# A change to a kernel

A Trainium2 kernel in Tile for eight cores. Each change is traced through the code before it is run; then its result is given, and at the end why.

## The inputs

From the reference program:

~~~python
kernel_name = 'mk_adaln_ffn_d1_seqx_r2_a36507'
~~~

The reference program's inputs, by name, type and shape, before any split over the cores:

~~~text
x: bfloat16 [4, 1024, 1024]
fside_BxSxS_0: bfloat16 [4, 1024, 1024]
cond_512: bfloat16 [4, 256]
L0_cond_w: bfloat16 [1024]
L0_cond_u: bfloat16 [1024]
L0_ffn_weight: bfloat16 [1024, 1024]
L0_ffn_bias: bfloat16 [1024]
~~~

## The kernel

This version passes the check below.

~~~python
from contextlib import ExitStack
from concourse import mybir, bass
from concourse.libnrt import PhysicalAddress, logical_to_physical_core_id, get_dma_mask_from_physical
from concourse.masks import make_identity
AF = mybir.ActivationFunctionType
OP = mybir.AluOpType
AX = mybir.AxisListType
ET = mybir.EngineType
BF = mybir.dt.bfloat16
F32 = mybir.dt.float32
CORES = ("core_a", "core_b", "hbm")
NB = 4
ORDER = """
c1 kca0 kcb0 eka0 cpe cw c2 ce cs ekb0 c3 cu wred wsg c7 wd
id0a0 ekva0 sd0a0 id0b0 ekvb0 sl2 wpe0 sd0b0 id10 wcp0 c4 sl0 wpe1 euk0 sd10 kc1
in00 kc2 wcp1 eukve0 c5 in10 c6 sn00 ent ek1 sn10 cde0 euk1 eukvo0 wbc ek2
ekm1 ekv2 euk2 cdo0 eukve1 ekv1 id01 lne0 eukvo2 id11 sd01 xb00 lno0 rqe0 cne0 xb10
sd11 rqo0 cno0 eukvo1 nme0 aek2 in01 nmo0 eukve2 in11 a2a0 sn01 tabS cde1 id02 sig0
cdo1 id12 g00 in02 sn11 sig1 g10 f0a0 sig2 sd02 f1a0 sig3 sd12 f0b0 tabE o00
f1b0 lne1 snd00 sn02 lno1 cne1 rqe1 nme1 cno1 xb02 rqo1 in12 nmo1 xb12 sl3 cde2
a2a1 sn12 cdo2 lne2 xb13 o10 lno2 g01 cne2 snd10 xb01 rqo2 cno2 kc3 rqe2 g11
nmo2 f0a1 ek3 nme2 xb03 a2a2 f0b1 ekv3 aek3 o01 xb11 f1a1 id03 euk3 id13 snd01
g12 f1b1 g02 in03 sd03 in13 o11 eukvo3 f0a2 snd11 sd13 f0b2 eukve3 sn03 cde3 o02
cdo3 lne3 snd02 f1xa2 sn13 rqe3 cne3 lno3 rqo3 cno3 nme3 f1xb2 nmo3 f1ya2 a2a3 o1x2
f1yb2 snd1x2 o1y2 snd1y2 g03 g13 wm f0xa3 f0xb3 f0ya3 o0x3 f0yb3 snd0x3 f1xa3 o0y3 f1xb3
snd0y3 f1ya3 o1x3 f1yb3 snd1x3 o1y3 snd1y3
""".split()
ENGINE = """
wred:S wsg:V sl2:S wcp0:V c4:G sl0:S wcp1:S eukve0:V eukvo0:G ekv2:V eukve1:G ekv1:V
eukvo2:V xb00:G xb10:G eukvo1:G eukve2:G id02:V id12:V g00:V g10:G xb02:G xb12:G sl3:S
xb13:G g01:V xb01:V g11:G xb03:G ekv3:V xb11:G id03:V id13:V g12:V g02:G eukvo3:G
eukve3:G g03:V g13:V
"""
EUK = 'dass'
INJ_DVE = '23'
K4 = True
XPE = ''
LATE = '123'
WARM = 8
PD = ''
Q2 = '1'
E30 = 10686474581524.463
def input_shard_spec():
    return {
        "x": (None, CORES, None),
        "fside_BxSxS_0": (None, None, CORES),
        "L0_cond_w": (CORES,),
        "L0_cond_u": (CORES,),
        "L0_ffn_weight": (CORES, None),
    }
def kernel(tc, ins, outs):
    nc = tc.nc
    V, S, G, T, SP = nc.vector, nc.scalar, nc.gpsimd, nc.tensor, nc.sync
    x, kv, cond = ins["x"], ins["fside_BxSxS_0"], ins["cond_512"]
    w, u = ins["L0_cond_w"], ins["L0_cond_u"]
    wt, bias = ins["L0_ffn_weight"], ins["L0_ffn_bias"]
    out = outs[0]
    groups = [list(range(8))]
    with (
        tc.sbuf_pool(name="const", bufs=1) as cp,
        tc.sbuf_pool(name="work", bufs=2) as wp,
        tc.psum_pool(name="ptr", bufs=2) as ptr,
        tc.psum_pool(name="pu", bufs=2) as pu,
        tc.psum_pool(name="pf", bufs=2) as pf,
        tc.psum_pool(name="po", bufs=2) as po,
    ):
        wall = cp.tile([128, 8, 1024], BF, name="wall")
        arecv = [cp.tile([128, 8, 128], BF, name=f"arecv{b}") for b in range(NB)]
        quarters = {"2": Q2, "3": "01"}
        names = [
            [f"{h}{q}" for h in "01" for q in ("xy" if h in quarters.get(str(b), "") else " ")] for b in range(NB)
        ]
        names = [[nm.strip() for nm in ns] for ns in names]
        pieces = [
            [(512 * int(nm[0]) + 256 * (nm[1:] == "y"), 256 if nm[1:] else 512) for nm in ns] for ns in names
        ]
        orecv = [
            [cp.tile([128, 7, n], BF, name=f"orecv{b}_{lo}") for lo, n in pieces[b]] for b in range(NB)
        ]
        vts = [cp.tile([128, 2, n], BF, name=f"vt{i}") for i, n in enumerate((512, 512, 1024))]
        vt = [vts[0][:, :, :], vts[1][:, :, :], vts[2][:, :, 0:512], vts[2][:, :, 512:1024]]
        xt = [cp.tile([128, 8, 128], BF, name=f"xt{b}") for b in range(NB)]
        xrow = [cp.tile([128, 1024], BF, name=f"xrow{b}") for b in range(NB)]
        wsb = wp.tile([128, 1024], BF, name="wsb", tag="at")
        condr = cp.tile([NB, 256], BF, name="condr")
        wu = cp.tile([128, 2], BF, name="wu")
        biasb = cp.tile([128, 1024], BF, name="biasb")
        def load_xrow(b):
            SP.dma_start(out=xrow[b][:], in_=x[b])
        with tc.manual_schedule(engines={ET.SP, ET.Activation}):
            SP.dma_start(out=condr[:], in_=cond[:, :])
            for i, (lo, n) in enumerate(((0, 1), (1, 1), (2, 2))):
                SP.dma_start_transpose(out=vts[i][:], in_=kv[lo : lo + n].rearrange("b (m e) c -> (b m) (e c)", e=2))
            for b in range(NB):
                if str(b) not in XPE:
                    SP.dma_start_transpose(out=xt[b][:], in_=x[b])
            S.preload_act_table_set("natural_log_exp_and_others")
            S.dma_start(out=wu[:, 0:1], in_=w[:].rearrange("(c o) -> c o", o=1))
            S.dma_start(out=wu[:, 1:2], in_=u[:].rearrange("(c o) -> c o", o=1))
            S.dma_start(out=wsb[:], in_=wt[:, :])
            for b in map(int, XPE):
                load_xrow(b)
            SP.dma_start(out=biasb[:], in_=bias[:].rearrange("(o f) -> o f", o=1).broadcast_to([128, 1024]))
            for b in range(NB):
                if str(b) not in XPE + LATE:
                    load_xrow(b)
        pid = SP.partition_id()
        ident = cp.tile([128, 128], BF, name="ident")
        make_identity(nc, ident[:])
        def small(name, n=NB, p=128):
            return cp.tile([p, n], F32, name=name)
        ones, sums, sdiag = small("ones", 128, NB), small("sums", 1, NB), small("sdiag", NB, NB)
        tf, dec, dec2, fac, lnfac, cap, lnf, lna = (small(n) for n in ("tf", "dec", "dec2", "fac", "lnfac", "cap", "lnf", "lna"))
        half1, slackb, uf, eu, kcap, ew, e1, tiny, thirty, lnhalf, asum, al2 = (
            small(n, 1) for n in ("half1", "slackb", "uf", "eu", "kcap", "ew", "e1", "tiny", "thirty", "lnhalf", "asum", "al2")
        )
        diag = [cp.tile([128, 128], BF, name=f"diag{b}") for b in range(NB)]
        power = [ident, diag[0]] + [cp.tile([128, 128], BF, name=f"power{i}") for i in (2, 3) if K4]
        dec4 = small("dec4")
        sgn = wp.tile([128, 1024], BF, name="sgn", tag="euk")
        wdiag = cp.tile([128, 128], BF, name="wdiag")
        wmine = cp.tile([128, 1024], BF, name="wmine")
        dummy = cp.tile([128, 256], BF, name="dummy")
        xb = [[cp.tile([128, 512], F32, name=f"xb{b}{h}") for h in range(2)] for b in range(NB)]
        aek = {}
        for b in map(int, INJ_DVE):
            aek[b] = [cp.tile([128, 513], BF, name=f"aek{b}{e}") for e in range(2)]
            G.memset(aek[b][0][:, 512:513], 0.0)
            G.memset(aek[b][1][:, 0:1], 0.0)
        engine = {n: {"S": S, "V": V, "G": G}[e] for n, e in (p.split(":") for p in ENGINE.split())}
        st = [dict(v=vt[b]) for b in range(NB)]
        g = {}
        ops = {}
        with (
            tc.manual_schedule(engines={ET.Activation, ET.PE, ET.DVE, ET.Pool, ET.SP}),
            ExitStack() as stack,
        ):
            def ent():
                cc = g["cc"] = stack.enter_context(
                    tc.collective(
                        replica_groups=groups,
                        shared_outs=[wall[:]] + [t[:] for t in arecv] + [t[:] for ts in orecv for t in ts],
                        sems=1 + NB + sum(len(p) for p in pieces) + 3,
                    )
                )
                g["sw"], g["sa"], g["so"], g["loc"] = cc.sems[0], cc.sems[1 : 1 + NB], cc.sems[1 + NB : -3], cc.sems[-3:]
            sent = []
            def warm(n, pool=po, **kw):
                ps = pool.tile([128, 512], F32, **kw) if kw else pool.tile([128, 512], F32, name="pout")
                for _ in range(n):
                    T.matmul(ps[:, 0:256], dummy[:, 0:128], dummy[:], start=True, stop=True)
            def c1():
                V.tensor_reduce(sums[:], condr[:], AX.X, OP.add)
                V.tensor_scalar(sdiag[:], ident[0:NB, 0:NB], sums[:, 0:1], None, OP.mult)
            def cpe():
                g["pc"] = pu.tile([128, NB], F32, name="pc", tag="u")
                T.matmul(g["pc"][:], ones[:], sdiag[:], start=True, stop=True)
            def cw():
                S.activation(ew[:], wu[:, 0:1], AF.Exp)
                S.activation(e1[:], ew[:], AF.Exp, scale=-1.0, bias=lnhalf[:, 0:1])
            def c2():
                V.tensor_scalar(tf[:], g["pc"][:], -1.0, 80.0, OP.mult, OP.min)
            def ce():
                S.activation(tf[:], tf[:], AF.Exp)
            def c3():
                V.tensor_scalar(tf[:], tf[:], 1.0, None, OP.add)
                V.reciprocal(tf[:], tf[:])
                V.tensor_scalar(dec[:], tf[:], 1.0, e1[:, 0:1], OP.add, OP.mult)
                V.tensor_scalar(diag[0][:], ident[:], dec[:, 0:1], None, OP.mult)
                V.tensor_tensor(dec2[:], dec[:], dec[:], OP.mult)
                if K4:
                    V.tensor_scalar(power[2][:], ident[:], dec2[:, 0:1], None, OP.mult)
                    V.tensor_scalar(power[3][:], ident[:], dec2[:, 0:1], dec[:, 0:1], OP.mult, OP.mult)
                    V.tensor_tensor(dec4[:], dec2[:], dec2[:], OP.mult)
            def cs():
                V.tensor_copy(uf[:], wu[:, 1:2])
                V.tensor_scalar(slackb[:], uf[:], -1.0, 30.0, OP.mult, OP.add)
                V.tensor_scalar(kcap[:], slackb[:], 30.0, 88.0, OP.max, OP.min)
            def cu():
                S.activation(eu[:], uf[:], AF.Exp)
            def c4():
                eng = engine["c4"]
                eng.tensor_scalar(fac[:], tf[:], 0.2, 0.8, OP.mult, OP.add)
                eng.tensor_scalar(cap[:], fac[:], 1e8, None, OP.mult)
                for b in range(1, NB):
                    eng.tensor_scalar(diag[b][:], ident[:], dec[:, b : b + 1], None, OP.mult)
            def c7():
                S.activation(lnf[:], tf[:], AF.Ln, scale=0.5, bias=half1[:, 0:1])
            def c6():
                V.tensor_scalar(lna[:], lnf[:], ew[:, 0:1], None, OP.subtract)
            def c5():
                S.activation(lnfac[:], fac[:], AF.Ln)
            def wred():
                if engine["wred"] is S:
                    S.activation(wmine[:], wsb[:], AF.Abs, accum_out=asum[:, 0:1])
                else:
                    V.tensor_reduce(asum[:], wsb[:], AX.X, OP.add, apply_absolute_value=True)
            def wsg():
                engine["wsg"].tensor_scalar(sgn[:], wsb[:], 0.0, 0.5, OP.is_ge, OP.subtract)
            def wd():
                V.tensor_scalar(al2[:], asum[:], 2.0 / 1024.0, None, OP.mult)
                V.tensor_scalar(wdiag[:], ident[:], al2[:, 0:1], None, OP.mult)
            def wpe(h):
                g[h] = po.tile([128, 512], F32, name="pout")
                for i in range(4):
                    cb = h * 4 + i
                    T.matmul(g[h][:, i * 128 : (i + 1) * 128], sgn[:, cb * 128 : (cb + 1) * 128], wdiag[:], start=True, stop=True)
            def wcp(h):
                cols = slice(h * 512, (h + 1) * 512)
                if engine[f"wcp{h}"] is S:
                    S.activation(wmine[:, cols], g[h][:], AF.Copy)
                else:
                    V.tensor_copy(wmine[:, cols], g[h][:])
            def wbc():
                cc = g["cc"]
                inc = cc.remote_dma_broadcast_einops(wall[:], wmine[:], remote_sem=g["sw"], repeat="R p f -> S p R f")
                cc.wait_inc(g["sw"], inc, acquire=[wall[:]])
            def sig_t(b):
                pt = st[b]["sigt"] = ptr.tile([128, 8, 128], BF, name="pt")
                for j in range(8):
                    T.transpose(pt[:, j, :], xrow[b][:, j * 128 : (j + 1) * 128], ident[:])
            def sigmoid(b):
                S.activation(xt[b][:], st[b]["sigt"][:] if str(b) in XPE else xt[b][:], AF.Sigmoid)
            def kc0(h):
                kc = st[0][f"kc{h}"] = cp.tile([128, 2, 256], BF, name=f"kc0{h}")
                V.tensor_scalar(kc[:], vt[0][:, :, 256 * h : 256 * h + 256], 30.0, None, OP.min)
            def ek0(h):
                ek = st[0][f"ek{h}"] = cp.tile([128, 2, 256], BF, name=f"ek0{h}")
                S.activation(ek[:], st[0][f"kc{h}"][:], AF.Exp)
            def ekv0(h):
                if h == 0:
                    st[0]["ekv"] = wp.tile([128, 2, 512], BF, name="ekv", bufs=3)
                cols = slice(256 * h, 256 * h + 256)
                V.tensor_tensor(st[0]["ekv"][:, :, cols], st[0][f"ek{h}"][:], st[0]["v"][:, :, cols], OP.mult)
            def id00(h):
                ea, eb = st[0]["ek0"], st[0].get("ek1")
                up = st[0][f"ud0{h}"] = pu.tile([128, 512], F32, name="up", tag="u")
                cur = ea if h == 0 else eb
                T.matmul(up[:, 0:256], ident[:], cur[:, 0, :], start=True, stop=False)
                if h == 1:
                    T.matmul(up[:, 0:1], diag[0][:], ea[:, 1, 255:256], start=False, stop=False)
                T.matmul(up[:, 1:256], diag[0][:], cur[:, 1, 0:255], start=False, stop=True)
            def sd00(h):
                a2 = dec2[:, 0:1].broadcast_to([128, 256])
                if h == 0:
                    st[0]["rd0"] = wp.tile([128, 512], BF, name="rd0")
                res = st[0]["rd0"]
                cols = slice(256 * h, 256 * h + 256)
                V.tensor_tensor_scan(
                    res[:, cols], a2, st[0][f"ud0{h}"][:, 0:256], 0.0 if h == 0 else res[:, 255:256], OP.mult, OP.add
                )
            def id10():
                ea, eb = st[0]["ek0"], st[0]["ek1"]
                up = st[0]["ud1"] = pu.tile([128, 512], F32, name="up", tag="u")
                T.matmul(up[:, 0:256], ident[:], ea[:, 1, :], start=True, stop=False)
                T.matmul(up[:, 256:512], ident[:], eb[:, 1, :], start=False, stop=False)
                T.matmul(up[:, 0:255], diag[0][:], ea[:, 0, 1:256], start=False, stop=False)
                T.matmul(up[:, 255:511], diag[0][:], eb[:, 0, :], start=False, stop=True)
            def by4(t):
                return [t[:, r % 2, r // 2 :: 2] for r in range(4)]
            def mac(out_ap, i, src, start=False, stop=False):
                T.matmul(out_ap, power[i][:], src, start=start, stop=stop)
            def k4_id00(h):
                xs = by4(st[0][f"ek{h}"])
                up = st[0][f"ud0{h}"] = pu.tile([128, 512], F32, name="up", tag="u")
                mac(up[:, 0:128], 0, xs[0], start=True)
                if h == 1:
                    before = by4(st[0]["ek0"])
                    for i in (1, 2, 3):
                        mac(up[:, 0:1], i, before[4 - i][:, 127:128])
                for i in (1, 2, 3):
                    mac(up[:, 1:128], i, xs[4 - i][:, 0:127], stop=i == 3)
            def k4_sd00(h):
                if h == 0:
                    st[0]["rd0"] = wp.tile([128, 512], BF, name="rd0")
                res = st[0]["rd0"]
                V.tensor_tensor_scan(
                    res[:, 128 * h : 128 * h + 128],
                    dec4[:, 0:1].broadcast_to([128, 128]),
                    st[0][f"ud0{h}"][:, 0:128],
                    0.0 if h == 0 else res[:, 127:128],
                    OP.mult,
                    OP.add,
                )
            def k4_id10():
                xa, xc = by4(st[0]["ek0"]), by4(st[0]["ek1"])
                up = st[0]["ud1"] = pu.tile([128, 512], F32, name="up", tag="u")
                mac(up[:, 0:128], 0, xa[3], start=True)
                mac(up[:, 128:256], 0, xc[3])
                for i in (1, 2, 3):
                    mac(up[:, 0:127], i, xa[i - 1][:, 1:128])
                    mac(up[:, 127:255], i, xc[i - 1], stop=i == 3)
            def k4_inject(back):
                xs = by4(st[0]["ekv"])
                up = st[0][f"un{back}"] = pu.tile([128, 512], F32, name="up", tag="u")
                mac(up[:, 0:256], 0, xs[3 if back else 0], start=True)
                for i in (1, 2, 3):
                    if back:
                        mac(up[:, 0:255], i, xs[i - 1][:, 1:256], stop=i == 3)
                    else:
                        mac(up[:, 1:256], i, xs[4 - i][:, 0:255], stop=i == 3)
            def k4_scan(nm, back):
                res = st[0][f"r{nm}{back}"] = wp.tile([128, 512], BF, name=f"r{nm}{back}")
                step = -1 if back else 1
                V.tensor_tensor_scan(
                    res[:, 0:256][:, ::step],
                    dec4[:, 0:1].broadcast_to([128, 256]),
                    st[0][f"u{nm}{back}"][:, 0:256][:, ::step],
                    0.0,
                    OP.mult,
                    OP.add,
                )
            def k4_combine(nm, e):
                ctr = st[0]["euk"][:, e, :] if nm == "d" else st[0][f"eukv{e}"][:]
                ps = st[0][f"c{nm}{e}"] = pf.tile([128, 512], F32, name="ps", tag="f")
                mac(ps[:], 0, ctr, start=True)
                for r in (e, e + 2):
                    o = ps[:, r // 2 :: 2]
                    for i in (1, 2):
                        if nm == "n":
                            mac(o, abs(r - i), by4(st[0]["ekv"])[i])
                        else:
                            mac(o[:, 0:128], abs(r - i), by4(st[0]["ek0"])[i])
                            mac(o[:, 128:256], abs(r - i), by4(st[0]["ek1"])[i])
                    mac(o, r, st[0][f"r{nm}0"][:, 0:256])
                    mac(o, 3 - r, st[0][f"r{nm}1"][:, 0:256], stop=r == e + 2)
            def front_kc(b):
                st[b]["kc"] = wp.tile([128, 2, 512], BF, name="kc")
                V.tensor_scalar(st[b]["kc"][:], st[b]["v"][:], kcap[:, 0:1] if EUK[b] == "a" else 30.0, None, OP.min)
            def front_ek(b):
                st[b]["ek"] = st[b]["E"] = wp.tile([128, 2, 512], BF, name="E")
                S.activation(st[b]["ek"][:], st[b]["kc"][:], AF.Exp)
            def front_ekm(b):
                st[b]["ek"] = wp.tile([128, 2, 512], BF, name="ekm", bufs=1)
                V.tensor_scalar(st[b]["ek"][:], st[b]["E"][:], E30, None, OP.min)
            def front_aek(b):
                S.activation(aek[b][0][:, 0:512], st[b]["kc"][:, 0, :], AF.Exp, bias=lna[:, b : b + 1])
                S.activation(aek[b][1][:, 1:513], st[b]["kc"][:, 1, :], AF.Exp, bias=lna[:, b : b + 1])
            def front_ekv(b):
                st[b]["ekv"] = wp.tile([128, 2, 512], BF, name="ekv", bufs=3)
                engine[f"ekv{b}"].tensor_tensor(st[b]["ekv"][:], st[b]["ek"][:], st[b]["v"][:], OP.mult)
            def front_sl(b):
                st[b]["sl"] = wp.tile([128, 2, 512], F32, name="slack", bufs=2)
                if engine[f"sl{b}"] is V:
                    V.tensor_scalar(st[b]["sl"][:], st[b]["v"][:], uf[:, 0:1], 30.0, OP.add, OP.min)
                else:
                    S.activation(st[b]["sl"][:], st[b]["v"][:], AF.Relu, scale=-1.0, bias=slackb[:, 0:1])
            def front_euk(b):
                st[b]["euk"] = wp.tile([128, 2, 512], BF, name="euk", tag="euk")
                if EUK[b] == "a":
                    V.tensor_scalar(st[b]["euk"][:], st[b]["E"][:], eu[:, 0:1], E30, OP.mult, OP.min)
                elif engine[f"sl{b}"] is V:
                    S.activation(st[b]["euk"][:], st[b]["sl"][:], AF.Exp)
                else:
                    S.activation(st[b]["euk"][:], st[b]["sl"][:], AF.Exp, scale=-1.0, bias=thirty[:, 0:1])
            def front_eukv(b, e):
                st[b][f"eukv{e}"] = wp.tile([128, 512], BF, name=f"eukv{e}")
                engine[f"eukv{'eo'[e]}{b}"].tensor_tensor(st[b][f"eukv{e}"][:], st[b]["euk"][:, e, :], st[b]["v"][:, e, :], OP.mult)
            SRC = {"d": "ek", "n": "ekv"}
            def inject(b, nm, back):
                if b == 0 and (nm == "d" or K4):
                    return (k4_id10() if K4 else id10()) if nm == "d" else k4_inject(back)
                d, src = diag[b][:], st[b][SRC[nm]]
                if nm == "d" and b in aek:
                    up = st[b][f"u{nm}{back}"] = wp.tile([128, 512], BF, name=f"ub{back}")
                    eng = engine[f"id{back}{b}"]
                    if back:
                        eng.tensor_tensor(up[:], src[:, 1, :], aek[b][0][:, 1:513], OP.add)
                    else:
                        eng.tensor_tensor(up[:], src[:, 0, :], aek[b][1][:, 0:512], OP.add)
                    return
                up = pu.tile([128, 512], F32, name="up", tag="u")
                if not back:
                    T.matmul(up[:], ident[:], src[:, 0, :], start=True, stop=False)
                    T.matmul(up[:, 1:512], d, src[:, 1, 0:511], start=False, stop=True)
                else:
                    T.matmul(up[:], ident[:], src[:, 1, :], start=True, stop=False)
                    T.matmul(up[:, 0:511], d, src[:, 0, 1:512], start=False, stop=True)
                st[b][f"u{nm}{back}"] = up
            def scan(b, nm, back):
                if b == 0 and K4:
                    return k4_scan(nm, back)
                a2 = dec2[:, b : b + 1].broadcast_to([128, 512])
                up = st[b][f"u{nm}{back}"]
                res = wp.tile([128, 512], BF, name=f"r{nm}{back}")
                if not back:
                    V.tensor_tensor_scan(res[:], a2, up[:], 0.0, OP.mult, OP.add)
                else:
                    V.tensor_tensor_scan(res[:, ::-1], a2, up[:, ::-1], 0.0, OP.mult, OP.add)
                st[b][f"r{nm}{back}"] = res
            def combine(b, nm, e):
                if b == 0 and K4:
                    return k4_combine(nm, e)
                d = diag[b][:]
                ctr = st[b]["euk"][:, e, :] if nm == "d" else st[b][f"eukv{e}"][:]
                fe, bo = st[b][f"r{nm}0"], st[b][f"r{nm}1"]
                onto = nm == "d" and str(b) in PD
                if onto:
                    ps = st[b][f"pd{e}"]
                else:
                    ps = pf.tile([128, 512], F32, name="ps", tag="f")
                    T.matmul(ps[:], ident[:], ctr, start=True, stop=False)
                T.matmul(ps[:], d if e else ident[:], fe[:], start=False, stop=False, skip_group_check=onto)
                T.matmul(ps[:], ident[:] if e else d, bo[:], start=False, stop=True, skip_group_check=onto)
                st[b][f"c{nm}{e}"] = ps
            def centre(b, e):
                ps = st[b][f"pd{e}"] = pf.tile([128, 512], F32, name="ps", tag="f")
                src = st[b]["sl"][:, e, :]
                if engine[f"sl{b}"] is V:
                    S.activation(ps[:], src, AF.Exp)
                else:
                    S.activation(ps[:], src, AF.Exp, scale=-1.0, bias=thirty[:, 0:1])
            def ln(b, e):
                st[b][f"ln{e}"] = wp.tile([128, 512], F32, name=f"ln{e}", bufs=1)
                S.activation(st[b][f"ln{e}"][:], st[b][f"cd{e}"][:], AF.Ln, bias=tiny[:, 0:1])
            def rq(b, e):
                st[b][f"rq{e}"] = wp.tile([128, 512], BF, name=f"rq{e}")
                S.activation(st[b][f"rq{e}"][:], st[b][f"ln{e}"][:], AF.Exp, scale=-1.0, bias=lnfac[:, b : b + 1])
            def num(b, e):
                if "at" not in st[b]:
                    st[b]["at"] = wp.tile([128, 8, 128], BF, name="at", tag="at")
                atv = st[b]["at"][:].rearrange("c s q -> c (s q)").rearrange("c (m e) -> c e m", e=2)
                V.scalar_tensor_tensor(atv[:, e, :], st[b][f"rq{e}"][:], cap[:, b : b + 1], st[b][f"cn{e}"][:], OP.min, OP.mult)
            def a2a(b):
                cc, sa = g["cc"], g["sa"]
                inc = cc.remote_dma_broadcast_einops(arecv[b][:], st[b]["at"][:], remote_sem=sa[b], rearrange="R p S q -> S p R q")
                cc.wait_inc(sa[b], inc, acquire=[arecv[b][:]])
                if b == 0:
                    for c in map(int, LATE):
                        G.memset(xrow[c][0:1, 0:1], 0.0)
                        load_xrow(c)
            def xbias(b, h):
                cols = slice(h * 512, (h + 1) * 512)
                engine[f"xb{h}{b}"].tensor_tensor(xb[b][h][:], xrow[b][:, cols], biasb[:, cols], OP.add)
            def gate(b, h):
                st[b][f"am{h}"] = wp.tile([128, 4, 128], BF, name=f"am{h}")
                blk = slice(4 * h, 4 * h + 4)
                engine[f"g{h}{b}"].tensor_tensor(st[b][f"am{h}"][:], arecv[b][:, blk, :], xt[b][:, blk, :], OP.mult)
            def ffn(b, i, part):
                lo, n = pieces[b][i]
                if part == 0:
                    st[b][f"po{i}"] = po.tile([128, 512], F32, name="pout")
                for r in range(4 * part, 4 * part + 4):
                    T.matmul(
                        st[b][f"po{i}"][:, 0:n],
                        st[b][f"am{part}"][:, r % 4, :],
                        wall[:, lo // 128 : (lo + n) // 128, r * 128 : (r + 1) * 128],
                        start=r == 0,
                        stop=r == 7,
                    )
            def ffn_out(b, i):
                lo, n = pieces[b][i]
                h, c = lo // 512, lo % 512
                ob = st[b][f"ob{i}"] = cp.tile([128, n], BF, name=f"ob{b}_{i}")
                V.tensor_tensor(ob[:], st[b][f"po{i}"][:, 0:n], xb[b][h][:, c : c + n], OP.add)
            def send(b, i):
                lo, n = pieces[b][i]
                cc, so, loc = g["cc"], g["so"], g["loc"]
                k = len(sent)
                sem, ob, dst_t = so[sum(len(p) for p in pieces[:b]) + i], st[b][f"ob{i}"], orecv[b][i]
                for arm in tc.SwitchCoreId([ET.Pool], n=128):
                    rank = arm.logical % 8
                    base = arm.logical - rank
                    node = arm.node_id_4
                    if rank == 0:
                        inc = 0
                        for r in range(1, 8):
                            src = logical_to_physical_core_id(base + r, node)
                            inc += bin(get_dma_mask_from_physical(src, arm.pa.phys)).count("1")
                        cc.wait_entry_barrier(synchronizes=[])
                        cc.wait_inc(sem, inc, acquire=[dst_t[:]])
                    else:
                        dst = PhysicalAddress.from_phys(logical_to_physical_core_id(base, node), node_id=node)
                        mask = get_dma_mask_from_physical(arm.pa.phys, dst.phys)
                        if k >= 3:
                            settle(k - 3, mask)
                        cc.remote_dma(
                            dst_t[:, rank - 1, :],
                            ob[:],
                            remote_sem=sem,
                            pid=dst.pnc,
                            routing_id=dst.rid,
                            dma_engine_mask=mask,
                            local_sem=loc[k % 3],
                        )
                sent.append(ob)
                ov = out[b].rearrange("(r q) o -> q r o", q=128)[:, :, lo : lo + n]
                with tc.If(pid == 0):
                    SP.dma_start(out=ov[:, 0, :], in_=ob[:])
                    SP.dma_start(out=ov[:, 1:8, :], in_=dst_t[:])
            def settle(k, mask):
                g["cc"].wait_inc(g["loc"][k % 3], bin(mask).count("1"), block_collective=True)
            def settle_all():
                for arm in tc.SwitchCoreId([ET.Pool], n=128):
                    rank = arm.logical % 8
                    if rank:
                        dst = PhysicalAddress.from_phys(
                            logical_to_physical_core_id(arm.logical - rank, arm.node_id_4), node_id=arm.node_id_4
                        )
                        mask = get_dma_mask_from_physical(arm.pa.phys, dst.phys)
                        for k in range(len(sent) - 3, len(sent)):
                            settle(k, mask)
            for f in (c1, cpe, cw, c2, ce, c3, cs, cu, c4, c5, c6, c7, wred, wsg, wd, wbc, ent):
                ops[f.__name__] = f
            ops["wm"] = lambda: warm(WARM, pu, name="up", tag="u")
            ops["tabS"] = lambda: S.preload_act_table_set("sigmoid_and_others")
            ops["tabE"] = lambda: S.preload_act_table_set("natural_log_exp_and_others")
            def add(name, f, *args):
                ops[name] = lambda: f(*args)
            for h in range(2):
                add(f"wpe{h}", wpe, h)
                add(f"wcp{h}", wcp, h)
                for nm, f in (("kc", kc0), ("ek", ek0), ("ekv", ekv0), ("id0", k4_id00 if K4 else id00), ("sd0", k4_sd00 if K4 else sd00)):
                    add(f"{nm}{'ab'[h]}0", f, h)
            for b in range(NB):
                for nm, f in (
                    ("kc", front_kc), ("ek", front_ek), ("ekv", front_ekv),
                    ("ekm", front_ekm), ("aek", front_aek), ("sl", front_sl), ("euk", front_euk), ("X", sig_t), ("sig", sigmoid), ("a2a", a2a),
                ):
                    add(f"{nm}{b}", f, b)
                for h in range(2):
                    e = "eo"[h]
                    for nm in "dn":
                        add(f"i{nm}{h}{b}", inject, b, nm, h)
                        add(f"s{nm}{h}{b}", scan, b, nm, h)
                        add(f"c{nm}{e}{b}", combine, b, nm, h)
                    for nm, f in (("eukv", front_eukv), ("ln", ln), ("rq", rq), ("nm", num)):
                        add(f"{nm}{e}{b}", f, b, h)
                    for nm, f in (("g", gate), ("xb", xbias)):
                        add(f"{nm}{h}{b}", f, b, h)
                    add(f"pd{e}{b}", centre, b, h)
                for i, nm in enumerate(names[b]):
                    add(f"o{nm}{b}", ffn_out, b, i)
                    add(f"snd{nm}{b}", send, b, i)
                    add(f"f{nm}a{b}", ffn, b, i, 0)
                    add(f"f{nm}b{b}", ffn, b, i, 1)
            V.memset(dummy[:], 0.0)
            V.memset(lnhalf[:], -0.6931471805599453)
            V.memset(tiny[:], 1e-19)
            V.memset(half1[:], 0.5)
            V.memset(thirty[:], 30.0)
            V.memset(ones[:], 1.0)
            warm(14)
            for name in ORDER:
                ops[name]()
            settle_all()
~~~

## The check

Each version is built for the chip and then run in the instruction-level simulator with its race detector on. The run must end, and the outputs must be finite and agree with the reference within bounds. A version can fail by a data race, a semaphore race, a deadlock, NaN or inf, wrong values, a read of memory that it has not written, or a refusal by the build. The simulator fills memory that was never written with NaN and refuses most reads of bytes that still belong to an earlier tile. Tile gives a tile its slot at its first write; tiles of one tag take their slots in the order in which the code first writes them, while other ready work may be reordered; a deadlock over slots is found when the kernel is built.

## Change 1, to the kernel above

~~~diff
--- before.py
+++ after.py
@@ -11,32 +11,32 @@
 CORES = ("core_a", "core_b", "hbm")
 NB = 4
 ORDER = """
-c1 kca0 kcb0 eka0 cpe cw c2 ce cs ekb0 c3 cu wred wsg c7 wd
-id0a0 ekva0 sd0a0 id0b0 ekvb0 sl2 wpe0 sd0b0 id10 wcp0 c4 sl0 wpe1 euk0 sd10 kc1
-in00 kc2 wcp1 eukve0 c5 in10 c6 sn00 ent ek1 sn10 cde0 euk1 eukvo0 wbc ek2
-ekm1 ekv2 euk2 cdo0 eukve1 ekv1 id01 lne0 eukvo2 id11 sd01 xb00 lno0 rqe0 cne0 xb10
-sd11 rqo0 cno0 eukvo1 nme0 aek2 in01 nmo0 eukve2 in11 a2a0 sn01 tabS cde1 id02 sig0
-cdo1 id12 g00 in02 sn11 sig1 g10 f0a0 sig2 sd02 f1a0 sig3 sd12 f0b0 tabE o00
-f1b0 lne1 snd00 sn02 lno1 cne1 rqe1 nme1 cno1 xb02 rqo1 in12 nmo1 xb12 sl3 cde2
-a2a1 sn12 cdo2 lne2 xb13 o10 lno2 g01 cne2 snd10 xb01 rqo2 cno2 kc3 rqe2 g11
-nmo2 f0a1 ek3 nme2 xb03 a2a2 f0b1 ekv3 aek3 o01 xb11 f1a1 id03 euk3 id13 snd01
-g12 f1b1 g02 in03 sd03 in13 o11 eukvo3 f0a2 snd11 sd13 f0b2 eukve3 sn03 cde3 o02
-cdo3 lne3 snd02 f1xa2 sn13 rqe3 cne3 lno3 rqo3 cno3 nme3 f1xb2 nmo3 f1ya2 a2a3 o1x2
-f1yb2 snd1x2 o1y2 snd1y2 g03 g13 wm f0xa3 f0xb3 f0ya3 o0x3 f0yb3 snd0x3 f1xa3 o0y3 f1xb3
-snd0y3 f1ya3 o1x3 f1yb3 snd1x3 o1y3 snd1y3
+c1 kca0 cpe cw c2 kcb0 ce cs eka0 ekb0 c3 cu sl0 wsg wred id0a0
+ekva0 sd0a0 id0b0 ekvb0 euk0 wd id10 sd0b0 c4 wpe1 sd10 c7 wcp1 in00 c6 c5
+kc1 in10 eukve0 sn00 wpe0 kc2 ek1 ent sn10 wcp0 aek2 cde0 euk1 eukvo0 wbc eukve1
+cdo0 lne0 ekm1 ekv1 rqe0 eukvo1 id01 sl2 lno0 id11 sd01 rqo0 xb13 cne0 euk2 sd11
+xb03 cno0 ek2 nme0 eukve2 X3 nmo0 tabS in01 eukvo2 ekv2 a2a0 in11 sn01 sig2 cde1
+id02 sig0 id12 cdo1 g00 in02 sn11 sig3 g10 f0a0 sig1 sd02 f1a0 tabE sd12 f0b0
+xb00 lne1 o00 lno1 f1b0 xb01 rqo1 sn02 snd00 cne1 rqe1 nme1 cno1 xb12 sl3 nmo1
+in12 xb10 a2a1 sn12 euk3 cde2 cdo2 lne2 eukvo3 o10 lno2 xb02 cne2 snd10 rqo2 g01
+cno2 kc3 rqe2 nmo2 g11 f0a1 nme2 ek3 xb11 a2a2 ekv3 f0b1 aek3 o01 f1a1 id03
+id13 snd01 sd03 f1b1 g02 in03 o11 in13 sd13 snd11 f0a2 sn03 cde3 g12 sn13 f0b2
+lne3 rqe3 cdo3 o02 eukve3 f1xa2 snd02 lno3 cne3 rqo3 cno3 nme3 f1xb2 nmo3 f1ya2 a2a3
+o1x2 f1yb2 snd1x2 o1y2 snd1y2 g03 g13 wm f0xa3 f0xb3 f0ya3 o0x3 f0yb3 snd0x3 f1xa3 o0y3
+f1ya3 snd0y3 f1xb3 f1yb3 o1x3 o1y3 snd1x3 snd1y3
 """.split()
 ENGINE = """
-wred:S wsg:V sl2:S wcp0:V c4:G sl0:S wcp1:S eukve0:V eukvo0:G ekv2:V eukve1:G ekv1:V
-eukvo2:V xb00:G xb10:G eukvo1:G eukve2:G id02:V id12:V g00:V g10:G xb02:G xb12:G sl3:S
-xb13:G g01:V xb01:V g11:G xb03:G ekv3:V xb11:G id03:V id13:V g12:V g02:G eukvo3:G
-eukve3:G g03:V g13:V
+sl0:S wsg:V wred:S c4:G wcp1:S eukve0:G wcp0:V eukvo0:G eukve1:V ekv1:V eukvo1:G sl2:V
+xb13:G xb03:G eukve2:G eukvo2:G ekv2:V id02:G id12:V g00:V g10:G xb00:G xb01:G xb12:G
+sl3:S xb10:G eukvo3:G xb02:V g01:V g11:G xb11:G ekv3:V id03:V id13:V g02:G g12:G
+eukve3:V g03:V g13:V
 """
 EUK = 'dass'
 INJ_DVE = '23'
 K4 = True
-XPE = ''
-LATE = '123'
-WARM = 8
+XPE = '3'
+LATE = '012'
+WARM = 9
 PD = ''
 Q2 = '1'
 E30 = 10686474581524.463
~~~

### Trace

1. The diff, hunk by hunk.
- `ORDER`: a new issue order for the same operations plus `X3`. It touches tags `u`, `f`, `pout`, `euk`, `slack`, `at`, `kc`, `E`, `ekv`, `eukv*`, `r**`, `am*`.
- `ENGINE`: `sl2` S to V; `wcp` split unchanged; `eukve0` V to G; `eukvo2` V to G; `id02`, `id12` V to G; `xb02` G to V; `xb01` V to G; `g12` V to G; `eukve3` G to V, and a few others.
- `XPE='3'`: `xt[3]` is no longer loaded by a transposing DMA; `xrow[3]` is loaded early; `pt` in pool `ptr` comes into use.
- `LATE='012'`: `xrow[0]` is now loaded in `a2a0`, and `xrow[3]` is not.
- `WARM=9`: one more dummy matmul in `wm`.

2. New path of `xt[3]`. Is it written before it is read? `load_xrow(3)` runs in the `for b in map(int, XPE)` loop. `X3` calls `sig_t(3)` and stores `st[3]["sigt"]`; `sig3` comes later and writes `xt[3]` from it; `g03` and `g13` come last. The layout is `pt[p,j,q] = xrow[q,128j+p]`, which is the block layout that `gate` pairs with `arecv[:, r, :]` (128 channels of core r). The indices agree, and agree with how `ffn` pairs block r with `wall`.

3. Legality of `pt`. [128,8,128] bf16 is 2048 B per partition, one bank. Pools hold ptr 2 + pu 2 + pf 2 + po 2 = 8 banks, the full PSUM. The Trainium skill's PSUM page says transposes write the input dtype, and that several transposes packed in one bank are fine because nothing accumulates. Each writes 128 contiguous bf16 elements starting on a 4-byte boundary, so pairs fall on whole words. ScalarE may read bf16 there. Legal.

4. Late rows. Is any `xrow[0..2]` read before `a2a0` creates the load? `xb13` and `xb03` precede `a2a0` and read `xrow[3]`, loaded early. `xb00`, `xb01`, `xb12`, `xb10`, `xb02`, `xb11` all follow it. `G.memset(xrow[c][0:1, 0:1], 0.0)` precedes the SP load in program order, a tracked write-after-write. Rows 0 to 2 are loaded only there, since `XPE + LATE` excludes every b from the early loop. `o00` follows `xb00`, `o10` follows `xb10`, `o01` `xb01`, `o11` `xb11`, `o02` `xb02`, `o1x2` `xb12`.

5. Early chain. `cs` precedes `sl0` (`slackb`), `kc1` (`kcap`) and `sl2` (`uf`). `c3` precedes `id0a0` (`power`). `wred` precedes `wd`, `wd` precedes `wpe1`, `wpe0`. `c4` precedes `c5`; `c7` precedes `c6`, and `c6` precedes `aek2`. `aek2` now precedes `ek2`: does it need `ek2`? It reads `kc2` and `lna` only, both ready. `id02` comes after both `ek2` and `aek2`. Closed.

6. Tag `u`, two slots: pc, id0a0, id0b0, id10, in00, in10, id01, id11, in01, in11, in02, in12, in03, in13, wm. Check that each follows the reader of the tile two places back.
- id0b0 after c2; id10 after sd0a0; in00 after sd0b0; in10 after sd10; id01 after sn00; id11 after sn10.
- in01 after sd01; in11 after sd11; in02 after sn01; in12 after sn11; in03 after sn02; in13 after sn12; wm after sn03.
All hold in the new list, so there is no cycle here.

7. Tag `f`: cne0 after lne0, cno0 after lno0, cde1 after nme0, cdo1 after nmo0, cne1 after lne1, cno1 after lno1. Then cde2 after nme1 and cdo2 after nmo1 (`sl3 nmo1 ... cde2 cdo2`), cne2 after lne2, cno2 after lno2, cde3 after nme2, cdo3 after nmo2, cne3 after lne3, cno3 after lno3. All hold.

8. Tag `pout`: the first warm tile, wpe1, wpe0, then the ffn pieces. f0a0 takes wpe1's slot after wcp1; f1a0 takes wpe0's after wcp0. f0a1 follows o00, f1a1 follows o10, f0a2 follows o01, f1xa2 follows o11, f1ya2 follows o02. At the tail, f0xa3 follows o1x2, f0ya3 follows o1y2, f1xa3 follows o0x3, and the moved `f1ya3` follows `o0y3`. Interleaving `f1ya3` before `f1xb3` opens two groups at once; does one clear the other's written-bits? They are separate `pout` tiles in separate banks, and `first_mm` clears one bank only. Closed.

9. Tag `euk`: sgn, euk0, euk1, euk2, euk3. euk1 needs wpe1 and wpe0 done; both precede it. euk2 needs eukve0, eukvo0, cde0, cdo0; all precede. euk3 needs eukve1, eukvo1, cde1, cdo1; all precede. Tag `slack`: sl0, sl2, sl3; sl3 follows euk0. Tag `at`: wsb, then batches 0 to 3; the second batch follows wred and wsg, and batch 2 (`nmo2`) follows a2a0.

10. Other SBUF tags. eukve2 follows cne0; eukvo2 follows cno0; eukvo3 follows cno1; eukve3 follows cne1. `ekv` has three slots and ekv3 follows cno0. sd02, sd12 follow cdo0; sd03 and sd13 follow cdo1; sn02 and sn12 follow cno0; sn03 and sn13 follow cno1. `ln` has one slot: lne1 after rqe0, lno1 after rqo0, lne2 after rqe1, lno2 after rqo1, lne3 after rqe2, lno3 after rqo2. `am0`: g02 follows f1a0, g03 follows f1a1; `am1`: g12 follows f1b0, g13 follows f1b1. kc3 follows ek1; ek3 follows ekm1 and euk1. All hold.

11. Engine moves. Does any put PSUM on GpSimd? `id02` and `id12` are the `aek` branch, adding SBUF tiles into an SBUF `ub`; `eukv*`, `xb*` and `g*` operands are all SBUF. `sl2` on V writes `min(v+uf, 30)`, and `front_euk` tests the same `engine["sl2"] is V` and applies plain Exp, so the pair stays consistent. `wcp1:S` and `wcp0:V` read PSUM on engines that may. Every name looked up in `engine` is listed: eight `xb`, eight `g`, eight `eukv`, four `id`, three `ekv`, three `sl`, and `c4`, `wred`, `wsg`, `wcp0`, `wcp1`.

12. Collectives. `ent` precedes `wbc`, and both `wcp` precede `wbc`. Does `snd00` on rank 0, which waits on Pool, hold up something that other ranks need for it? Their `snd00` needs `o00`, hence a2a0 and wbc, both earlier on rank 0. `snd10` follows a2a0 in the same way, snd01 follows a2a1. The sends keep the order 00, 10, 01, 11, 02, 1x2, 1y2, 0x3, 0y3, 1x3, 1y3, so `k % 3` and the `loc` semaphores see the same sequence. `o1y3` before `snd1x3` changes nothing in it.

13. Activation tables. All four `sig` fall between `tabS` and `tabE`, and no Exp or Ln is issued on S between them. `lne1` follows `tabE`. Gates: g00/g10 follow sig0 and a2a0; g01/g11 follow sig1 and a2a1; g02/g12 follow sig2 and a2a2.

14. Weighing. No operation reads a name or bytes not yet written, every slot reuse follows its last reader in the issue order, and that order is a valid sequential order on every core. The riskiest new access is the bf16 PSUM tile of `X3`; it closes on `S.activation(xt[b][:], st[b]["sigt"][:] if str(b) in XPE else xt[b][:], AF.Sigmoid)` after the early `load_xrow(3)`. The forecast is a pass.

Verdict before the run: it passes the check (chance of passing: 91 in 100).

### Result

The version passed the check.

## Why change 1 passed

A near version deadlocked:

~~~text
concourse.bass_interp.DeadlockException: Deadlock detected!
Tile E_352 (needed by I-353, InstActivation from kernel.py::332) is waiting for a slot of tag 'E' (without tag= or offset=, a tile's tag is its name) of pool 'work' (bufs=2); all of that tag's slots are held by E_326, E_339.
Tile ps_409 (needed by I-410, InstMatmult from kernel.py::262) is waiting for a slot of tag 'f' of pool 'pf' (bufs=2); all of that tag's slots are held by ps_356, ps_375.
If the tiles on a line above must be live at the same time, raise bufs= for their tag or give some of them another tag.
[cut]
~~~

From that version to this one:

~~~diff
--- before.py
+++ after.py
@@ -12,23 +12,23 @@
 NB = 4
 ORDER = """
-c1 kca0 cpe cw c2 kcb0 eka0 ce cs ekb0 c3 sl0 wred ekva0 id0a0 wsg
-sd0a0 c7 id0b0 euk0 ekvb0 sd0b0 wd id10 kc1 sl3 c4 sd10 in00 kc2 wpe0 ek1
-eukve0 kc3 wpe1 wcp0 c5 ek2 in10 ekm1 wcp1 ent ek3 ekv2 cde0 wbc c6 lne0
-cdo0 sn00 aek2 sn10 id01 eukvo0 id11 lno0 ekv1 sd01 cne0 cu sd11 xb03 rqo0 cno0
-rqe0 xb13 euk1 nme0 tabS in01 nmo0 eukve1 in11 a2a0 eukvo1 sig2 X3 sn01 id02 cde1
-sig0 sn11 cdo1 sig3 id12 g00 in02 sig1 sd02 in12 g10 tabE f0a0 sd12 lne1 xb00
-f0b0 sn02 lno1 rqe1 cne1 xb10 o00 rqo1 cno1 nme1 snd00 sl2 nmo1 f1a0 xb02 a2a1
-sn12 euk2 f1b0 eukve2 xb01 o10 cde2 euk3 g01 snd10 cdo2 lne2 eukvo2 g11 rqe2 f0a1
-xb11 eukve3 lno2 ekv3 cne2 rqo2 eukvo3 cno2 nme2 aek3 xb12 nmo2 f0b1 a2a2 id03 o01
-f1a1 sd03 snd01 f1b1 id13 g02 in03 o11 in13 snd11 sd13 f0a2 g12 cde3 sn03 f0b2
-lne3 sn13 rqe3 cdo3 o02 cne3 snd02 lno3 cno3 rqo3 nme3 f1xa2 nmo3 f1ya2 a2a3 f1xb2
-f1yb2 o1x2 o1y2 snd1x2 snd1y2 g03 g13 wm f0xa3 f0xb3 f0ya3 o0x3 f0yb3 snd0x3 f1xa3 o0y3
+c1 kca0 cpe cw c2 kcb0 ce cs eka0 ekb0 c3 cu sl0 wsg wred id0a0
+ekva0 sd0a0 id0b0 ekvb0 euk0 wd id10 sd0b0 c4 wpe1 sd10 c7 wcp1 in00 c6 c5
+kc1 in10 eukve0 sn00 wpe0 kc2 ek1 ent sn10 wcp0 aek2 cde0 euk1 eukvo0 wbc eukve1
+cdo0 lne0 ekm1 ekv1 rqe0 eukvo1 id01 sl2 lno0 id11 sd01 rqo0 xb13 cne0 euk2 sd11
+xb03 cno0 ek2 nme0 eukve2 X3 nmo0 tabS in01 eukvo2 ekv2 a2a0 in11 sn01 sig2 cde1
+id02 sig0 id12 cdo1 g00 in02 sn11 sig3 g10 f0a0 sig1 sd02 f1a0 tabE sd12 f0b0
+xb00 lne1 o00 lno1 f1b0 xb01 rqo1 sn02 snd00 cne1 rqe1 nme1 cno1 xb12 sl3 nmo1
+in12 xb10 a2a1 sn12 euk3 cde2 cdo2 lne2 eukvo3 o10 lno2 xb02 cne2 snd10 rqo2 g01
+cno2 kc3 rqe2 nmo2 g11 f0a1 nme2 ek3 xb11 a2a2 ekv3 f0b1 aek3 o01 f1a1 id03
+id13 snd01 sd03 f1b1 g02 in03 o11 in13 sd13 snd11 f0a2 sn03 cde3 g12 sn13 f0b2
+lne3 rqe3 cdo3 o02 eukve3 f1xa2 snd02 lno3 cne3 rqo3 cno3 nme3 f1xb2 nmo3 f1ya2 a2a3
+o1x2 f1yb2 snd1x2 o1y2 snd1y2 g03 g13 wm f0xa3 f0xb3 f0ya3 o0x3 f0yb3 snd0x3 f1xa3 o0y3
 f1ya3 snd0y3 f1xb3 f1yb3 o1x3 o1y3 snd1x3 snd1y3
 """.split()
 ENGINE = """
-sl0:S wred:S wsg:V sl3:S c4:G eukve0:G wcp0:V wcp1:V ekv2:V eukvo0:V ekv1:G xb03:G
-xb13:G eukve1:G eukvo1:V id02:G id12:G g00:V g10:G xb00:G xb10:G sl2:S xb02:G eukve2:V
-xb01:G g01:V eukvo2:V g11:V xb11:V eukve3:G ekv3:V eukvo3:G xb12:G id03:V id13:V g02:G
-g12:G g03:V g13:V
+sl0:S wsg:V wred:S c4:G wcp1:S eukve0:G wcp0:V eukvo0:G eukve1:V ekv1:V eukvo1:G sl2:V
+xb13:G xb03:G eukve2:G eukvo2:G ekv2:V id02:G id12:V g00:V g10:G xb00:G xb01:G xb12:G
+sl3:S xb10:G eukvo3:G xb02:V g01:V g11:G xb11:G ekv3:V id03:V id13:V g02:G g12:G
+eukve3:V g03:V g13:V
 """
 EUK = 'dass'
~~~

Reordering could most easily have broken tag `E`: two slots, three tiles (`ek1`, `ek2`, `ek3`). Batch 1's `E` is read by `ekm1` and, since `EUK[1]` is `'a'`, by `euk1`. The rule, from the code and the message: the third first write waits for an earlier tile's last reader, so that reader must not depend on anything queued behind it on the same engine.

In the near version `ek3` stands on ScalarE ahead of `cu`, `aek2` and `lne0`, and ahead of `euk1` in the order. `euk1` reads `eu`, which `cu` writes, so E_326 (likely batch 1's) cannot be released. E_339 (likely batch 2's) is read by `id02`, which needs `aek2`, also behind `ek3`. Hence E_352 waits for ever. The message's second line follows: ps_409 (likely `cne0`) needs a bank of `f` held by ps_356 and ps_375 (likely `cde0`, `cdo0`), and `lne0` is stuck behind `ek3`.

The passing order runs `cu` in its first line, then `ek1`, `euk1`, `ekm1`, `ek2`, with `aek2` before `ek2`, and issues `ek3` only after `id02` and `id12`. The kernel before the change also had `cu` and `euk1` ahead of `ek3`.

On a chip. No chip run of this version is shown, and a pass in the simulator leaves that open.

The trace in hindsight. The forecast was right. Step 10 decided it: "ek3 follows ekm1 and euk1" is the fact the near version broke, in its `euk1` half (`ekm1` still came before `ek3` there), though the closing weighed `X3` as riskiest and `cu` before `euk1` was never named. Step 12's "`snd00` on rank 0, which waits on Pool" does not hold for the arrivals: `cc.wait_inc(sem, inc, acquire=[dst_t[:]])` has no `block_collective=True`, so it only declares a count and itself holds no engine; later accesses to `dst_t` wait. Its conclusion stands. Step 1 is false in "`id02`, `id12` V to G": the new list has `id02:G` but keeps `id12:V`, and its "a few others" is one move only, `eukve1` G to V. Step 11 holds all the same, since the operands of `id02` and `id12` lie in SBUF on either engine. The recounted slot orders for `u`, `f`, `pout` and `euk` are correct. The pass settles, in the simulator, the late row loads and the `X3` transpose.

To carry over. When an issue order is rearranged, list for each tag with fewer slots than tiles the last readers of the tile being replaced, and check that neither those readers nor their inputs, such as `eu` from `cu`, sit behind the new tile's writer on its engine.
